# A change to a kernel

A Trainium2 kernel in raw Bass. Each change is traced through the code before it is run; then its result is given, and at the end why.

## The inputs

From the reference program:

~~~python
kernel_name = 'mk_cond_seq_d2_seqx_r2_87fb6e'
~~~

The reference program's inputs, by name, type and shape:

~~~text
x: float32 [8, 512, 512]
cond_2048: float32 [8, 1024]
mask_BxSx1_fk1: float32 [8, 512, 1]
mask_BxS_ik0: int32 [8, 512]
L0_cond_ln_w: float32 [512]
L0_cond_ln_b: float32 [512]
L0_cond_Wq: float32 [512, 512]
L0_cond_bq: float32 [512]
L0_cond_Wk: float32 [512, 512]
L0_cond_bk: float32 [512]
L0_cond_Wv: float32 [512, 512]
L0_cond_bv: float32 [512]
L0_cond_W_emb: float32 [1024, 1024]
L0_cond_b_emb: float32 [1024]
L0_cond_ln2_w: float32 [512]
L0_cond_ln2_b: float32 [512]
L0_cond_W_out: float32 [512, 512]
L0_cond_b_out: float32 [512]
L1_cond_norm_scale: float32 [512]
L1_cond_norm_bias: float32 [512]
L1_cond_Wq: float32 [512, 512]
L1_cond_bq: float32 [512]
L1_cond_Wk: float32 [512, 512]
L1_cond_bk: float32 [512]
L1_cond_Wv: float32 [512, 512]
L1_cond_bv: float32 [512]
L1_cond_film_emb_W: float32 [1024, 1024]
L1_cond_film_emb_b: float32 [1024]
L1_cond_film_norm_scale: float32 [512]
L1_cond_film_norm_bias: float32 [512]
L1_cond_film_out_W: float32 [512, 512]
L1_cond_film_out_b: float32 [512]
~~~

## The kernel

This version passes the check below. Parts that the changes do not touch are left out, as marked.

~~~python
from contextlib import ExitStack
import concourse.bass as bass
from concourse import mybir
P = 128
LAYERS = 2
B, S, D, E = 8, 512, 512, 1024
T = S // P
C = D // P
KE = E // P
UNITS = LAYERS * B
LAST = UNITS - 1
HEADS = (8, 16)
EPS = 1e-5
RING = 6
HALF = P // 2
UP = 2.0**13
# ... lines 17 to 22 left out
EXP_BITS = 0x7F800000
# ... lines 24 to 26 left out
I32 = mybir.dt.int32
# ... lines 28 to 30 left out
LN_W, LN_B, B_K, LN2_W, LN2_B, B_EMB = 0, 4, 8, 12, 16, 20
COLS = 28
V_BOUND, FILM = 4, 5
XR = 4
K_, V_, Q_, O_ = range(4)
PREPARED = ((K_, Q_, V_, O_), (K_, V_, Q_, O_))
# ... lines 37 to 40 left out
def tiles_of(name, unit, which=range(4)):
# ... lines 42 to 55 left out
def bank_of(name, i, unit):
    if name in "VQ":
        name = "first" if (name == "V") != (unit in Q_FIRST) else "second"
    elif name == "O" and unit >= LAST - 1:
# ... lines 60 to 70 left out
        for before in reversed(PLACES[:here]):
# ... lines 72 to 76 left out
def build(nc, x_d, emb_d, mask0_d, mask1_d, w_d, bias_d, wemb_d, cols_d, ident_d, blocks_d, out_d):
    with ExitStack() as ctx:
        def sb(name, shape, dt):
            return ctx.enter_context(nc.sbuf_tensor("sb_" + name, shape, dt))
        def sem(name):
            return ctx.enter_context(nc.semaphore(name))
# ... lines 83 to 109 left out
        cols = sb("cols", [P, LAYERS, COLS], F32)
# ... lines 111 to 124 left out
        ln_up = sb("ln_up", [P, LAYERS, 4, C], F32)
        peak_all = sb("peak_all", [P, LAYERS, 8], F32)
        scale_up = sb("scale_up", [P, LAYERS, 8], F32)
        scale_down = sb("scale_down", [P, LAYERS, 8], F32)
# ... lines 129 to 166 left out
        def y_at(t):
            at = t % 2 * C * HALF
            return ring_banks[:, BANKS["Y"][t // 2 * 2]:BANKS["Y"][t // 2 * 2] + 2, at:at + C * HALF]
# ... lines 170 to 193 left out
        film_part = [slice(c * 32, c * 32 + 32) for c in range(C)]
# ... lines 195 to 202 left out
        def xu(u):
            at = u % XR * T
            return x[:, at:at + T, :]
        def xt(u, t):
            return x[:, u % XR * T + t, :]
        w_hi = ([w[:] for w in w_hi0], [w_hi1[:, m] for m in range(3)] + [w_hi0[K_][:]])
        w_lo = ([w[:] for w in w_lo0], [w_lo1[:, m] for m in range(3)] + [w_lo0[K_][:]])
# ... lines 210 to 215 left out
        def sum_at(n):
            return film_ps[:, 2 * P + n:2 * P + n + 1]
        def tanh_at(unit, t):
            return tanh[:, t % 2, :] if unit == LAST else (att_ps[:].rearrange("p c n -> p (c n)"), film_ps[:])[t % 2]
        shift_ps = {(0, K_): ring[4], (0, Q_): ring[5]}
        def shift_at(layer, m):
            return shift_ps.get((layer, m), att_ps[:].rearrange("p c n -> p (c n)"))
        def shift_rows(layer, m):
            if layer == 0:
                return tanh[:, 0] if m == V_ else rows_now[:, int(m == Q_)]
            return rows_now[:, 0]
        x0_loaded = [sem(f"x0_loaded{t}") for t in range(T)]
        x_loaded = [sem(f"x_loaded{i}") for i in range(XR)]
        emb_loaded, cols_loaded, ident_loaded, blocks_loaded = sem("emb_loaded"), sem("cols_loaded"), sem("ident_loaded"), sem("blocks_loaded")
        v_column_loaded, mask_stored = sem("v_column_loaded"), sem("mask_stored")
        row_bias_loaded = [sem(f"row_bias_loaded{i}") for i in range(LAYERS)]
        wk_loaded = [sem(f"wk_loaded{c}") for c in range(C)]
        w_loaded = [sem(f"w_loaded{i}") for i in range(4)]
        film_w_loaded = [[sem(f"film_w_loaded{i}{j}") for j in range(2)] for i in range(LAYERS)]
        film_stored, rows_loaded = sem("film_stored"), sem("rows_loaded")
        first_rows_spread, first_rows_ready, v_bias_up = sem("first_rows_spread"), sem("first_rows_ready"), sem("v_bias_up")
        mask_loaded, mask_rows_loaded, out_stored = sem("mask_loaded"), sem("mask_rows_loaded"), sem("out_stored")
        mask0_loaded, mask0_ready, mask1_rows_loaded = sem("mask0_loaded"), sem("mask0_ready"), sem("mask1_rows_loaded")
        done = {name: sem("pe_" + name) for name in ("K", "V", "Q", "O", "Y")}
# ... lines 240 to 246 stand in the diff
        mask_ready, mask_scale_ready, mask_cols_ready = sem("mask_ready"), sem("mask_scale_ready"), sem("mask_cols_ready")
        v_masked, v_hi_ready, v_lo_ready = sem("v_masked"), sem("v_hi_ready"), sem("v_lo_ready")
        v_full = sem("v_full")
        last_v_low, v_bias_loaded = sem("last_v_low"), sem("v_bias_loaded")
        late_qt_hi, late_qt_lo = sem("late_qt_hi"), sem("late_qt_lo")
        turn_allowed = sem("turn_allowed")
        k_hi_ready, k_lo_ready, q_hi_ready, q_lo_ready = sem("k_hi_ready"), sem("k_lo_ready"), sem("q_hi_ready"), sem("q_lo_ready")
        kt_hi_ready, kt_lo_ready, qt_hi_ready, qt_lo_ready = (
            sem("kt_hi_ready"), sem("kt_lo_ready"), sem("qt_hi_ready"), sem("qt_lo_ready"))
        k_top_ready, k_shift_ready, k_exp, k_sum_scaled, k_recip_ready = (
            sem("k_top_ready"), sem("k_shift_ready"), sem("k_exp"), sem("k_sum_scaled"), sem("k_recip_ready"))
        q_max_ready, q_centred, q_exp, q_summed, q_sum_scaled, q_recip_ready = (
            sem("q_max_ready"), sem("q_centred"), sem("q_exp"), sem("q_summed"), sem("q_sum_scaled"), sem("q_recip_ready"))
        x_stats_ready, x_mv_ready, x_var_ready, x_rstd_ready, x_affine_ready = (
            sem("x_stats_ready"), sem("x_mv_ready"), sem("x_var_ready"), sem("x_rstd_ready"), sem("x_affine_ready"))
        x_summed, x_minus_ready, x_squared = sem("x_summed"), sem("x_minus_ready"), sem("x_squared")
        xh_ready, xp_hi_ready, xp_lo_ready = sem("xh_ready"), sem("xp_hi_ready"), sem("xp_lo_ready")
        x0_hi_ready, x0_lo_ready, xt_hi_ready, xt_lo_ready = sem("x0_hi_ready"), sem("x0_lo_ready"), sem("xt_hi_ready"), sem("xt_lo_ready")
        y_stats_ready, y_mv_ready, y_var_ready, y_rstd_ready = (
            sem("y_stats_ready"), sem("y_mv_ready"), sem("y_var_ready"), sem("y_rstd_ready"))
        y_scaled, z_ready, tanh_ready, h_ready = sem("y_scaled"), sem("z_ready"), sem("tanh_ready"), sem("h_ready")
        h_hi_ready, h_lo_ready, ht_hi_ready, ht_lo_ready = sem("h_hi_ready"), sem("h_lo_ready"), sem("ht_hi_ready"), sem("ht_lo_ready")
        x_biased, o_scaled, x_added = sem("x_biased"), sem("o_scaled"), sem("x_added")
        w_peak, w_scale_ready, w_scaled, w_hi_ready = sem("w_peak"), sem("w_scale_ready"), sem("w_scaled"), sem("w_hi_ready")
# ... lines 271 to 273 left out
        consts_ready, emb_tanh_ready, emb_ready = sem("consts_ready"), sem("emb_tanh_ready"), sem("emb_ready")
        dve_chain = sem("dve_chain")
        def prepared(layer, m):
            return 4 * layer + PREPARED[layer].index(m) + 1
# ... lines 278 to 287 left out
        def _(sp):
# ... lines 289 to 294 left out
            def load_w(layer, m):
# ... lines 296 to 301 left out
                if (layer, m) == (0, K_):
                    for c in range(C):
                        sp.dma_start(stages[0][K_][:, c, :], w_d[0][K_][c * P:c * P + P, :]).then_inc(wk_loaded[c], 16)
# ... lines 305 to 319 left out
            def store_table(layer):
                sp.wait_ge(film_ready, layer + 1)
# ... lines 322 to 325 left out
            def turn(out, source, ready, value, turned):
                sp.wait_ge(ready, value)
                sp.sem_inc(turn_allowed, 1)
                sp.dma_start_transpose(out, source).then_inc(turned, 16)
# ... lines 330 to 344 left out
            def turn_x(u, j):
# ... lines 346 to 349 left out
                for out, source, ready, turned in ((xt_hi, flat_x[0], xp_hi_ready, xt_hi_ready), (xt_lo, flat_x[1], xp_lo_ready, xt_lo_ready)):
                    turn(out[:, 2 * j:2 * j + 2].rearrange("p t c m -> p (t c) m"), source[:, 2 * j * D:2 * (j + 1) * D],
# ... lines 352 to 371 left out
            def step(u):
# ... lines 373 to 378 left out
                elif u < LAST - 1:
# ... lines 380 to 385 left out
                if u == PREP - 1:
                    sp.wait_ge(o0_ready, 1)
                    load_w(1, K_)
                elif u == PREP:
                    sp.wait_ge(film_half, 4)
                    load_w(1, V_)
                elif u == PREP + 2:
                    sp.wait_ge(w_ready[1], 1)
                    load_w(1, Q_)
                elif u == PREP + 3:
# ... lines 396 to 412 left out
            load_w(0, K_)
            load_w(0, Q_)
            sp.dma_start(mask_add[:, 0, :], mask0_d[0:1, :].broadcast_to([P, S])).then_inc(mask0_loaded, 16)
            load_w(0, V_)
# ... lines 417 to 427 left out
            for u in range(1, UNITS):
                step(u)
# ... lines 430 to 436 left out
        def _(pe):
            def take_bank(name, i, unit):
# ... lines 439 to 443 left out
                elif unit == 0 and name == "K":
                    pe.wait_ge(x0_lo_ready, i + 1)
                elif unit == 0 and name == "Q":
                    pe.wait_ge(shift_folded, folded(0, (K_, Q_)[i]))
                return bank(name, i, unit)
            def product(out, pairs, at=()):
                for n, (lhs, rhs) in enumerate(pairs):
                    for place, other in at:
# ... lines 452 to 457 left out
            def first_keys():
                hi, lo = w_hi[0][K_], w_lo[0][K_]
# ... lines 460 to 469 left out
                sum_w(0, Q_)
# ... lines 471 to 474 left out
                for i in range(C):
# ... lines 476 to 480 left out
                    if i == 1:
                        shift_sums(0, K_)
                shift_sums(0, Q_)
                shift_parts(0, V_)
                sum_w(0, V_)
            def project_keys(u, tiles=range(C), between=lambda i: None):
                hi, lo = w_hi[layer_of(u)][K_], w_lo[layer_of(u)][K_]
                for i in tiles:
                    f = slice(i * P, i * P + P)
# ... lines 490 to 493 left out
            def keys_of_first_half(u, i):
                hi, lo = w_hi[layer_of(u)][K_], w_lo[layer_of(u)][K_]
# ... lines 496 to 498 left out
                f = slice(i * P, i * P + P)
# ... lines 500 to 502 left out
            def keys_by_halves(u):
                hi, lo = w_hi[layer_of(u)][K_], w_lo[layer_of(u)][K_]
# ... lines 505 to 509 left out
                for i in range(2):
                    f = slice(i * P, i * P + P)
# ... lines 512 to 515 left out
                for i in range(2):
                    f = slice(i * P, i * P + P)
# ... lines 518 to 520 left out
            def project_tokens(name, unit, m, a_hi, a_lo, tiles=range(T), between=lambda i: None, at=()):
                hi, lo = w_hi[layer_of(unit)][m], w_lo[layer_of(unit)][m]
                for i in tiles:
                    out = take_bank(name, i, unit)
                    product(out, split_pairs(lambda c: a_hi[:, i, c, :], lambda c: a_lo[:, i, c, :],
                                             lambda c: hi[:, c, :], lambda c: lo[:, c, :]), at).then_inc(done[name], 1)
                    between(i)
            def output(unit, tiles=range(T), between=lambda i: None, at=()):
                project_tokens("O", unit, O_, ht_hi, ht_lo, tiles, between, at)
            def ln2_in_rows():
                pe.wait_ge(cols_loaded, 16)
                for layer in range(LAYERS):
                    for n, at in enumerate((LN2_W, LN2_B)):
                        for c in range(C):
                            column = cols[:, layer, at + c:at + c + 1].broadcast_to([P, 32])
# ... lines 536 to 538 left out
            def film_product(layer, half):
# ... lines 540 to 545 left out
                for c in range(C):
                    at = B_EMB + C * half + c
                    nc.tensor.matmul(out[film_part[c], :], cols[:, layer, at:at + 1].broadcast_to([P, 32]), ident[:], start=True, stop=False)
# ... lines 549 to 553 left out
            def bound_film(layer):
                pe.wait_ge(film_peak, layer + 1)
                nc.tensor.matmul(sum_at(FILM), ones[:], peak[:, layer, FILM:FILM + 1], start=True, stop=True).then_inc(film_bounded, 1)
            def first_rows():
                pe.wait_ge(film_ready, 1)
                pe.wait_ge(v_biased, 4)
                for c in range(C):
                    at = c % 2 * 2 * P
                    last = nc.tensor.matmul(ring[4 + c // 2][:, at:at + 2 * P], ident[:, 32 * c:32 * c + 1].broadcast_to([P, P]),
                                            film[:].rearrange("p n e -> p (n e)"), start=True, stop=True)
                last.then_inc(first_rows_spread, 1)
            def sum_w(layer, m):
                pe.wait_ge(w_peak, prepared(layer, m))
                if prepared(layer, m) > 1:
                    pe.wait_ge(w_scale_ready, prepared(layer, m) - 1)
                if m == V_:
                    nc.tensor.matmul(sum_at(V_BOUND), ones[:], peak[:, layer, V_BOUND:V_BOUND + 1], start=True, stop=True)
                nc.tensor.matmul(sum_at(m), ones[:], peak[:, layer, m:m + 1], start=True, stop=True).then_inc(w_summed, 1)
            def shift_parts(layer, m):
                if m != K_:
                    pe.wait_ge(w_loaded[m], 16 * (layer + 1))
                elif layer:
                    pe.wait_ge(w_loaded[K_], 16)
# ... lines 577 to 580 left out
                for c in range(C):
                    if (layer, m) == (0, K_):
                        pe.wait_ge(wk_loaded[c], 16)
                    column = cols[:, layer, LN_B + c:LN_B + c + 1].broadcast_to([P, 32])
                    last = nc.tensor.matmul(out[c * 32:c * 32 + 32, :], column, stages[layer][m][:, c, :], start=True, stop=True)
                last.then_inc(shift_part, 1)
            def shift_sums(layer, m):
                pe.wait_ge(shift_copied, folded(layer, m))
                out, rows = shift_at(layer, m), shift_rows(layer, m)
                if (layer, m) in ((0, K_), (1, K_), (1, V_)):
# ... lines 591 to 595 left out
            def pairs_of_heads(c, pairs):
                for n, (lhs, rhs) in enumerate(pairs):
                    for j in range(2):
                        g = slice(j * HALF, j * HALF + HALF)
                        last = nc.tensor.matmul(att_ps[g, c, g], lhs[:, g], rhs[:, g], start=(n == 0), stop=(n == len(pairs) - 1))
                return last
            def attention(u):
# ... lines 603 to 607 left out
                for c in range(C):
                    f = slice(c * P, c * P + P)
# ... lines 610 to 614 left out
            def first_attention():
                pe.wait_ge(kt_hi_ready, 16)
                pe.wait_ge(kt_lo_ready, 16)
                for tiles in (range(T - 1), (T - 1,)):
# ... lines 619 to 622 left out
                    for c in range(C):
                        f = slice(c * P, c * P + P)
                        for t in tiles:
                            pairs = ((tile(kt_hi, c, t), v_hi[:, t, f]), (tile(kt_hi, c, t), v_lo[:, t, f]), (tile(kt_lo, c, t), v_hi[:, t, f]))
                            for n, (lhs, rhs) in enumerate(pairs):
                                for j in range(2):
                                    g = slice(j * HALF, j * HALF + HALF)
# ... lines 630 to 632 left out
            def attend(u):
                pe.wait_ge(qt_hi_ready, 16 * (u + 1))
                if u not in Q_FIRST:
                    pe.wait_ge(att_lo_ready, att_count(u))
                for pair in ((0, 1), (2, 3)):
                    take_bank("Y", pair[0], u)
                    if u == LAST and pair[0] == 2:
                        pe.wait_ge(late_qt_hi, 16)
                    if u == 0 and pair[0] == 2:
                        pe.wait_ge(first_rows_ready, C)
                    for t in pair:
                        for c in range(C):
                            if u in Q_FIRST and t == 0:
                                pe.wait_ge(att_lo_ready, (att_count(u - 1) if u else 0) + c + 1)
                            for n, part in enumerate((att_hi, att_lo)):
                                for j in range(2):
                                    g = slice(j * HALF, j * HALF + HALF)
                                    nc.tensor.matmul(y_at(t)[:, j, c * HALF:c * HALF + HALF], tile(qt_hi, t, c)[g, :], part[g, c, g],
                                                     start=(t % 2 == c == n == 0), stop=False)
                    if pair[0] == 0:
                        pe.wait_ge(qt_lo_ready, 16 * (u + 1))
                    elif u == LAST:
                        pe.wait_ge(late_qt_lo, 16)
                    for t in pair:
                        for c in range(C):
                            for j in range(2):
                                g = slice(j * HALF, j * HALF + HALF)
                                last = nc.tensor.matmul(y_at(t)[:, j, c * HALF:c * HALF + HALF], tile(qt_lo, t, c)[g, :], att_hi[g, c, g],
                                                        start=False, stop=(t == pair[1] and c == C - 1))
                        last.then_inc(done["Y"], 1)
            def first_unit():
                def with_q(i):
                    if i == 1:
                        shift_sums(0, V_)
                        pe.wait_ge(w_scale_ready, prepared(0, V_))
# ... lines 668 to 673 left out
                project_tokens("V", 0, V_, xt_hi, xt_lo)
# ... lines 675 to 679 left out
                sum_w(0, O_)
                attend(0)
            def step(u):
                shifted = PREPARED[1][u - PREP] if PREP <= u < PREP + 3 else None
                def with_q(i):
                    if u == 1 and i >= 2:
                        film_product(1, i - 2)
                    if shifted is not None and i == 0:
                        pe.wait_ge(h_ready, 4 * u)
                        shift_parts(1, shifted)
                    elif shifted is not None and i == 2:
                        shift_sums(1, shifted)
                def with_o(i):
                    if u == 1 and i == 3:
                        bound_film(1)
                    if PREP <= u < PREP + 4 and i == 3:
                        sum_w(1, PREPARED[1][u - PREP])
# ... lines 697 to 702 left out
                project_tokens("V", u, V_, xt_hi, xt_lo)
                if u == B:
                    pe.wait_ge(w_ready[1], 3)
                project_tokens("Q", u, Q_, xt_hi, xt_lo, between=with_q)
                if shifted is not None:
                    pe.wait_ge(shift_folded, folded(1, shifted))
                pe.wait_ge(h_ready, 4 * u)
                attention(u)
                if u == 1:
                    pe.wait_ge(o0_ready, 1)
                if u == B + 1:
                    pe.wait_ge(w_ready[1], 4)
                pe.wait_ge(ht_hi_ready, 16 * u)
                pe.wait_ge(ht_lo_ready, 16 * u)
                output(u - 1, between=with_o)
                attend(u)
            def last_unit(u):
                keys_by_halves(u)
                project_keys(u, (2, 3))
                project_tokens("Q", u, Q_, xt_hi, xt_lo)
                project_tokens("V", u, V_, xt_hi, xt_lo)
                pe.wait_ge(ht_hi_ready, 16 * u)
                pe.wait_ge(ht_lo_ready, 16 * u)
# ... lines 726 to 733 stand in the diff
                out = (att_ps[:].rearrange("p c n -> p (c n)"), film_ps[:])[t % 2]
                if t < 2:
                    pe.wait_ge(att_ready, att_count(LAST))
                    pe.wait_ge(h_ready, 4 * LAST)
                else:
                    pe.wait_ge(h_lo_ready, 4 * LAST + t - 1)
                pe.wait_ge(h_ready, 4 * LAST + t + 1)
                for c in range(C):
                    last = nc.tensor.transpose(out[:, c * P:c * P + P], kt_or_y[:, t, c * P:c * P + P], ident[:])
                last.then_inc(h_turned, 1)
            def last_output(t, at=()):
                pe.wait_ge(h_hi_ready, 4 * LAST + t + 1)
                pe.wait_ge(h_lo_ready, 4 * LAST + t + 1)
                output(LAST, (t,), at=at)
            pe.wait_ge(ident_loaded, 16)
            pe.wait_ge(mask_rows_loaded, 16)
            nc.tensor.transpose(att_ps[:, 0, 0:B * T], mask_rows[0], ident[0:B * T, 0:B * T]).then_inc(mask_turned, 1)
# ... lines 751 to 763 stand in the diff
            for u in range(1, LAST):
                step(u)
            last_unit(LAST)
            last_output(0, ((6, lambda: turn_h(1)),))
            last_output(1, ((7, lambda: turn_h(2)),))
            last_output(2, ((7, lambda: turn_h(3)),))
            last_output(3)
        @block.vector
        def _(dve):
            links = [0]
            def link(ins):
                links[0] += 1
                ins.then_inc(dve_chain, 1)
                dve.wait_ge(dve_chain, links[0])
# ... lines 778 to 787 stand in the diff
                rows = row_peak[:, layer, m, :]
                if (layer, m) != (0, K_):
                    if m == K_:
                        dve.wait_ge(w_loaded[m], 16)
                    else:
                        dve.wait_ge(w_loaded[m], (64 if m == O_ else 16) * (layer + 1))
                    link(nc.vector.tensor_reduce(rows, stages[layer][m][:], AX_X, ALU.max, apply_absolute_value=True))
                if (layer, m) == (0, V_):
                    link(nc.vector.tensor_tensor(bias_rows[:], rows, ln_bias_abs[:], ALU.mult))
                    link(nc.vector.tensor_reduce(bias_row_sum[:], bias_rows[:], AX_X, ALU.add))
                if m != O_:
                    link(nc.vector.tensor_tensor(rows, rows, ln_abs[:, layer, :], ALU.mult))
                link(nc.vector.tensor_reduce(at, rows, AX_X, ALU.max))
                if m == V_:
                    bound = peak[:, layer, V_BOUND:V_BOUND + 1]
                    link(nc.vector.tensor_reduce(bound, rows, AX_X, ALU.add))
                    if layer == 0:
                        link(nc.vector.tensor_scalar(bound, bound, NORM_MAX, bias_row_sum[:], ALU.mult, ALU.add))
                    else:
                        link(nc.vector.tensor_scalar(bound, bound, NORM_MAX, None, ALU.mult))
                        top = film_tops[:, 0:1]
                        link(nc.vector.tensor_reduce(top, v_column[:], AX_X, ALU.max, apply_absolute_value=True))
                        link(nc.vector.tensor_tensor(bound, bound, top, ALU.add))
                nc.vector.tensor_scalar(at, at, TINY, None, ALU.max).then_inc(w_peak, 1)
            def first_row_peak(c):
                dve.wait_ge(wk_loaded[c], 16)
# ... lines 814 to 838 stand in the diff
            def fold(layer, m):
                dve.wait_ge(shift_summed, folded(layer, m))
                columns = shift_at(layer, m)[:, 0:C]
                if m == K_:
                    bias, shift = cols[:, layer, B_K:B_K + C], columns
                elif layer and m == V_:
                    dve.wait_ge(v_column_loaded, 16)
                    bias, shift = v_column[:], columns
                else:
                    dve.wait_ge(row_bias_loaded[layer], 32)
                    bias, shift = (bias_q[layer] if m == Q_ else bias_v)[:], shift_at(layer, m)
                if (layer, m) == (0, V_):
                    dve.wait_ge(v_bias_up, 1)
                    nc.vector.scalar_tensor_tensor(out=bias, in0=shift, scalar=scale_up[:, 0, V_BOUND:V_BOUND + 1], in1=bias, op0=ALU.mult,
                                                   op1=ALU.add).then_inc(shift_folded, 1)
                    dve.wait_ge(shift_folded, folded(0, V_))
                    return
                nc.vector.tensor_tensor(bias, shift, bias, ALU.add).then_inc(shift_folded, 1)
                dve.wait_ge(shift_folded, folded(layer, m))
# ... lines 858 to 864 stand in the diff
                link(nc.vector.tensor_scalar(v_column_up[:], v_column[:], up, ONE, ALU.mult, ALU.mult))
            def first_x_low(t):
                dve.wait_ge(x0_hi_ready, t + 1)
                nc.vector.tensor_tensor(xt_lo[:, t], ring[t].rearrange("p (c m) -> p c m", c=C), xt_hi[:, t], ALU.subtract
                                        ).then_inc(x0_lo_ready, 1)
            def split_low(m):
                for c in range(C):
                    dve.wait_ge(w_hi_ready, 4 * prepared(0, m) - C + c + 1)
                    nc.vector.scalar_tensor_tensor(out=w_lo[0][m][:, c, :], in0=stages[0][m][:, c, :], scalar=ln_up[:, 0, m, c:c + 1],
                                                   in1=w_hi[0][m][:, c, :], op0=ALU.mult, op1=ALU.subtract).then_inc(w_ready[0], 1)
            def rows_of_film(layer):
                dve.wait_ge(film_half, 2 * layer + 2)
                dve.wait_ge(ln2_ready, 1)
                if layer:
                    dve.wait_ge(film_stored, 64)
                for n in range(2):
                    link(nc.vector.scalar_tensor_tensor(out=film[:, n, :], in0=film_at(0), scalar=1.0, in1=ln2_rows[:, layer, n, :],
                                                        op0=ALU.add, op1=ALU.mult))
                link(nc.vector.tensor_tensor(film[:, 1, :], film_at(1), film[:, 1, :], ALU.add))
            def find_film_peak(layer):
                link(nc.vector.tensor_reduce(film_tops[:], film[:], AX_X, ALU.max, apply_absolute_value=True))
                at = peak[:, layer, FILM:FILM + 1]
                link(nc.vector.scalar_tensor_tensor(out=at, in0=film_tops[:, 0:1], scalar=NORM_MAX, in1=film_tops[:, 1:2],
                                                    op0=ALU.mult, op1=ALU.add))
# ... lines 889 to 897 stand in the diff
            def output_scale(layer):
                link(nc.vector.tensor_tensor(down_o[:, layer:layer + 1], scale_down[:, layer, O_:O_ + 1],
                                             scale_down[:, layer, FILM:FILM + 1], ALU.mult))
            def x_statistics(pair):
                lo, hi = 2 * pair, 2 * pair + 2
                for t in range(lo, hi):
                    dve.wait_ge(x0_loaded[t], 16)
                    nc.vector.bn_stats(x_stats[:, t, :], xt(0, t)).then_inc(x_stats_ready, 1)
                wait_here(x_stats_ready, hi, 4)
                for t in range(lo, hi):
                    nc.vector.bn_aggr(x_mean_var[:, t, :], x_stats[:, t, :]).then_inc(x_mv_ready, 1)
                dve.wait_ge(x_mv_ready, hi)
                nc.vector.tensor_scalar(x_var[:, lo:hi], x_mean_var[:, lo:hi, 1], EPS, X_UP**-2, ALU.add, ALU.mult).then_inc(x_var_ready, 1)
            def x_affine(pair):
                lo, hi = 2 * pair, 2 * pair + 2
                dve.wait_ge(x_rstd_ready, pair + 1)
                nc.vector.scalar_tensor_tensor(out=x_add[:, lo:hi], in0=x_mean_var[:, lo:hi, 0], scalar=-1.0, in1=x_rstd[:, lo:hi],
                                               op0=ALU.mult, op1=ALU.mult).then_inc(x_affine_ready, 1)
            def masked_keys(u, i):
                if u:
                    dve.wait_ge(mask_loaded, 16 * u)
                else:
                    dve.wait_ge(mask0_ready, 1)
                wait_here(done["K"], 4 * u + i + 1, i)
                nc.vector.tensor_tensor_reduce(k_or_qt[:, i, :], bank("K", i, u), mask_add[:, u % 2, :], scale_down[:, layer_of(u), K_:K_ + 1],
                                               -3.4e38, ALU.add, ALU.max, k_max[:, i:i + 1]).then_inc(k_masked, 1)
            def key_shift(u):
                bias_k = cols[:, layer_of(u), B_K:B_K + C]
# ... lines 926 to 941 left out
            def values(u, t):
                layer = layer_of(u)
                dve.wait_ge(done["V"], 4 * u + t + 1)
                down = scale_down[:, layer, V_:V_ + 1]
# ... lines 946 to 963 left out
            def queries(u, t):
# ... lines 965 to 967 left out
                nc.vector.scalar_tensor_tensor(out=here, in0=here, scalar=scale_down[:, layer, Q_:Q_ + 1],
# ... lines 969 to 990 left out
            def query_sums(u, tiles=range(T)):
                layer, heads = layer_of(u), HEADS[layer_of(u)]
                for t in tiles:
                    dve.wait_ge(q_exp, 4 * u + t + 1)
                    nc.vector.tensor_reduce(q_sum[:, t, 0:heads], by_head(q[:, t, :], u), AX_X, ALU.add).then_inc(q_summed, 1)
# ... lines 996 to 1006 left out
            def residual(unit, t):
                layer = layer_of(unit)
                dve.wait_ge(x_biased, 4 * (unit + 1))
                dve.wait_ge(done["O"], 4 * unit + t + 1)
                nc.vector.scalar_tensor_tensor(out=xt(unit, t), in0=bank("O", t, unit), scalar=down_o[:, layer:layer + 1],
                                               in1=xt(unit, t), op0=ALU.mult, op1=ALU.add).then_inc(x_new, 1)
# ... lines 1013 to 1076 left out
            def first_unit():
                find_peak(0, Q_)
                dve.wait_ge(emb_loaded, 16)
                link(nc.vector.tensor_scalar(emb_half, emb, 0.5, None, ALU.mult))
# ... lines 1081 to 1084 left out
                link(nc.vector.tensor_reduce(v_bound[:, 0:1], bias_v[:], AX_X, ALU.max, apply_absolute_value=True))
                find_scale(0, Q_)
                split_low(K_)
                find_peak(0, V_)
                fold(0, K_)
                masked_keys(0, 0)
                masked_keys(0, 1)
                masked_keys(0, 2)
                masked_keys(0, 3)
                key_shift(0)
                fold(0, Q_)
                find_scale(0, V_)
                key_sums(0)
                queries(0, 0)
                split_low(V_)
                for i in range(C):
                    low_keys(0, i)
                fold(0, V_)
                queries(0, 1)
                queries(0, 2)
                values(0, 0)
                queries(0, 3)
                values(0, 1)
                rows_of_film(0)
                find_film_peak(0)
                values(0, 2)
                find_peak(0, O_)
# ... lines 1112 to 1120 stand in the diff
                    output_scale(0)
                attended_all(0, scales_of_output)
            def second_keys_beside_h():
                masked_keys(1, 0)
                masked_keys(1, 1)
                affine(0, 0)
                masked_keys(1, 2)
                masked_keys(1, 3)
                key_shift(1)
                for t in range(1, T):
                    affine(0, t)
                gate(0, 0)
                key_sums(1)
                gate(0, 1)
                values(1, 0)
                values(1, 1)
                for i in range(C):
                    low_keys(1, i)
                gate(0, 2)
                gate(0, 3)
            def step(u):
                prepares = PREPARED[1][u - PREP] if PREP <= u < PREP + 4 else None
                if u == 1:
                    second_keys_beside_h()
# ... lines 1145 to 1153 left out
                query_sums(u)
                query_recip(u)
                for t in range(T):
                    residual(u - 1, t)
                    if u == 1 and t == 1:
                        rows_of_film(1)
                        find_film_peak(1)
                    elif prepares is not None and t == 1:
                        find_peak(1, prepares)
                if prepares is not None:
                    find_scale(1, prepares)
                attended_all(u)
                if prepares == O_:
                    output_scale(1)
                    v_scales(1)
                if u == 1:
                    film_scales(1)
            def last_unit(u):
                keys_beside_h(u)
                for t in range(T):
                    queries(u, t)
                values(u, 2)
                values(u, 3)
                query_sums(u)
# ... lines 1178 to 1184 stand in the diff
                nc.vector.memset(spare[:, 6:7], 0.0).then_inc(h_up_ready, 1)
            def last_h_low(t):
                dve.wait_ge(h_hi_ready, 4 * LAST + t + 1)
                nc.vector.scalar_tensor_tensor(out=ht_lo[:, t], in0=turned_h(t), scalar=h_up[:], in1=ht_hi[:, t], op0=ALU.mult,
                                               op1=ALU.subtract).then_inc(h_lo_ready, 1)
            def tail():
                for t in range(T):
                    attended(LAST, t)
                    y_statistics(LAST, t)
                    y_moments(LAST, (t,))
# ... lines 1195 to 1200 stand in the diff
                residual(LAST, 3)
            nc.vector.memset(minus_half[:], -0.5).then_inc(consts_ready, 1)
            nc.vector.memset(ones[:], 1.0).then_inc(consts_ready, 1)
            link(nc.vector.memset(ln_one[:], LN_ONE))
            link(nc.vector.memset(emb_wide[:], 0.0))
            x_statistics(0)
            dve.wait_ge(cols_loaded, 16)
            for layer in range(LAYERS):
                link(nc.vector.tensor_reduce(ln_abs[:, layer, :], cols[:, layer, LN_W:LN_W + C].unsqueeze(2), AX_X, ALU.max,
                                             apply_absolute_value=True))
            link(nc.vector.tensor_reduce(ln_bias_abs[:], cols[:, 0, LN_B:LN_B + C].unsqueeze(2), AX_X, ALU.max, apply_absolute_value=True))
            x_affine(0)
            x_statistics(1)
            first_row_peak(0)
            x_affine(1)
            for c in range(1, C):
                first_row_peak(c)
            find_peak(0, K_)
            dve.wait_ge(mask_turned, 1)
            nc.vector.tensor_copy(mask_cols[:], att_ps[:, 0, 0:B * T]).then_inc(mask_cols_ready, 1)
            first_x_low(0)
            find_scale(0, K_)
            for t in range(1, T):
                first_x_low(t)
            first_unit()
            for u in range(1, LAST):
                step(u)
# ... lines 1228 to 1230 left out
        def _(act):
            def scale_of(layer, m, c):
                return scale_up[:, layer, m:m + 1] if m == O_ else ln_up[:, layer, m, c:c + 1]
            def split_high(m):
                act.wait_ge(w_scale_ready, prepared(0, m))
                for c in range(C):
                    nc.scalar.activation(w_hi[0][m][:, c, :], stages[0][m][:, c, :], ACT.Copy, scale=scale_of(0, m, c)).then_inc(w_hi_ready, 1)
            def scale_and_split(layer, m):
                act.wait_ge(w_scale_ready, prepared(layer, m))
# ... lines 1240 to 1243 left out
                n = 0 if (layer, m) == (0, Q_) else 4 * (prepared(layer, m) - 3)
# ... lines 1245 to 1308 left out
            def tanh_of(unit, t):
# ... lines 1310 to 1313 left out
                elif t == 0:
                    act.wait_ge(att_ready, att_count(unit))
                elif unit == 0 or PREP <= unit < PREP + 4:
                    act.wait_ge(w_scale_ready, 4 + (unit - PREP + 1 if unit else 0))
                elif unit == 1:
                    act.wait_ge(film_ready, 2)
                nc.scalar.activation(tanh_at(unit, t), y_of(unit)[:, t, :], ACT.Tanh, scale=scale_down[:, layer, FILM:FILM + 1]
# ... lines 1321 to 1326 left out
            def high_h(unit, t):
# ... lines 1328 to 1330 left out
                elif t == 0:
                    act.wait_ge(x_squared, 8)
                nc.scalar.copy(hp_hi[:, t, :], y_of(unit)[:, t, :]).then_inc(h_hi_ready, 1)
            def high_values(u, tiles):
# ... lines 1335 to 1340 left out
                for t in tiles:
                    if u == LAST and t < 2:
                        act.wait_ge(done["V"], 4 * u + t + 1)
                        nc.scalar.activation(v_of(u)[:, t, :], bank("V", t, u), ACT.Copy, scale=scale_down[:, layer, V_:V_ + 1]
# ... lines 1345 to 1347 left out
                    elif layer:
                        act.wait_ge(done["V"], 4 * u + t + 1)
                        nc.scalar.activation(v_hi[:, t, :], bank("V", t, u), ACT.Copy, scale=scale_down[:, layer, V_:V_ + 1]
# ... lines 1351 to 1360 left out
            def exponent_of_queries(u, t):
# ... lines 1362 to 1364 left out
                elif u:
# ... lines 1366 to 1398 left out
            def copy_first_rows():
                act.wait_ge(first_rows_spread, 1)
                out = rows_now[:].rearrange("p n (j c e) -> p n j c e", j=2, c=C)
                for c in range(C):
                    at = c % 2 * 2 * P
                    nc.scalar.copy(out[:, :, :, c, :], ring[4 + c // 2][:, at:at + 2 * P].rearrange("p (n j e) -> p n j e", n=2, j=2)
                                   ).then_inc(first_rows_ready, 1)
            def first_unit():
                copy_shift(0, K_)
# ... lines 1408 to 1413 left out
                copy_shift(0, V_)
                for i in range(C):
                    exponent_of_keys(0, i)
                act.wait_ge(w_scale_ready, prepared(0, V_))
                nc.scalar.activation(bias_v[:], bias_v[:], ACT.Copy, scale=scale_up[:, 0, V_BOUND:V_BOUND + 1]).then_inc(v_bias_up, 1)
                split_high(V_)
# ... lines 1420 to 1439 left out
            def step(u):
# ... lines 1441 to 1447 left out
                if prepares is not None:
# ... lines 1449 to 1454 left out
                elif u == B:
# ... lines 1456 to 1482 left out
            act.dma_start(cols[:], cols_d).then_inc(cols_loaded, 16)
            act.dma_start(mask_rows[0], mask0_d.rearrange("b (t p) -> (b t) p", p=P)).then_inc(mask_rows_loaded, 16)
            act.dma_start(emb, emb_d).then_inc(emb_loaded, 16)
            act.dma_start(mask_rows[1].bitcast(I32), mask1_d.rearrange("b (t p) -> (b t) p", p=P)).then_inc(mask1_rows_loaded, 16)
            act.wait_ge(consts_ready, 1)
# ... lines 1488 to 1496 left out
            split_high(K_)
# ... lines 1498 to 1502 left out
            for u in range(1, LAST):
                step(u)
# ... lines 1505 to 1519 left out
        def _(pool):
            def mask_terms_of(layer):
# ... lines 1522 to 1524 left out
                else:
                    pool.wait_ge(mask1_rows_loaded, 16)
                    nc.gpsimd.tensor_scalar(mask_terms[1], mask_rows[1].bitcast(I32), 1.0, MASKED_OUT, ALU.is_equal, ALU.mult
# ... lines 1528 to 1531 left out
            def first_x_power(pair):
                at = slice(2 * pair, 2 * pair + 2)
                pool.wait_ge(x_var_ready, pair + 1)
                nc.gpsimd.tensor_tensor(x_rstd[:, at], x_var[:, at], minus_half[:, at], ALU.pow).then_inc(x_rstd_ready, 1)
# ... lines 1536 to 1544 left out
            def y_power(unit, pair):
                pool.wait_ge(y_var_ready, 2 * unit + pair + 1)
                at = slice(2 * pair, 2 * pair + 2)
                nc.gpsimd.tensor_tensor(y_rstd[:, at], y_var[:, at], minus_half[:, at], ALU.pow).then_inc(y_rstd_ready, 1)
# ... lines 1549 to 1584 left out
            def low_weight(layer, m, ready):
                for c in range(C):
                    pool.wait_ge(w_hi_ready, 4 * prepared(layer, m) - C + c + 1)
                    last = nc.gpsimd.tensor_tensor(w_lo[layer][m][:, c, :], stages[layer][m][:, c, :], w_hi[layer][m][:, c, :], ALU.subtract)
                last.then_inc(ready, 1)
            def first_unit():
# ... lines 1591 to 1595 left out
                pool.wait_ge(shift_summed, folded(0, V_))
# ... lines 1597 to 1601 left out
            def step(u):
# ... lines 1603 to 1628 left out
                elif u == B:
# ... lines 1630 to 1653 left out
            pool.wait_ge(consts_ready, 1)
# ... lines 1655 to 1662 left out
            for u in range(1, LAST):
                step(u)
# ... lines 1665 to 1682 left out
def kernel(**inputs):
# ... lines 1684 to 1692 left out
    arrays = {
        "x": a["x"], "mask0": mask0, "mask1": mask1,
        "emb": np.ascontiguousarray(by_partition(a["cond_2048"], KE).transpose(0, 2, 1)),
        "cols": np.stack([np.concatenate([by_partition(a[n], a[n].size // P) for n in names], 1) for names in _COLS], 1),
# ... lines 1697 to 1706 left out
    build(nc, ap["x"], ap["emb"], ap["mask0"], ap["mask1"],
          [[ap[n] for n in names] for names in _W], [[ap[n] for n in names] for names in _ROWS],
          [ap[n] for n in _WEMB], ap["cols"], ap["ident"], ap["blocks"], out)
    r = run_bass_kernel_spmd(nc, [arrays], core_ids=[0])
    return r.results[0]["out_0"]
~~~

## The check

Each version is built for the chip and then run in the instruction-level simulator with its race detector on. The run must end, and the outputs must be finite and agree with the reference within bounds. A version can fail by a data race, a semaphore race, a deadlock, NaN or inf, wrong values, a read of memory that it has not written, or a refusal by the build. The simulator fills memory that was never written with NaN and refuses most reads of bytes that still belong to an earlier tile.

## Change 1, to the kernel above

~~~diff
--- before.py
+++ after.py
@@ -240,7 +240,7 @@
         x0_turned, h_turned, att_summed = sem("x0_turned"), sem("h_turned"), sem("att_summed")
         w_summed, mask_turned = sem("w_summed"), sem("mask_turned")
         film_half, ln2_turned, ln2_ready = sem("film_half"), sem("ln2_turned"), sem("ln2_ready")
-        film_peak, film_bounded, film_scaled, film_ready = sem("film_peak"), sem("film_bounded"), sem("film_scaled"), sem("film_ready")
+        film_peak, film_bounded, film_ready = sem("film_peak"), sem("film_bounded"), sem("film_ready")
         shift_part, shift_copied, shift_summed, shift_folded = sem("shift_part"), sem("shift_copied"), sem("shift_summed"), sem("shift_folded")
         k_masked, v_biased, q_biased, x_new, y_ready = sem("k_masked"), sem("v_biased"), sem("q_biased"), sem("x_new"), sem("y_ready")
         att_ready, att_hi_ready, att_lo_ready = sem("att_ready"), sem("att_hi_ready"), sem("att_lo_ready")
@@ -726,8 +726,7 @@
                 output(u - 1, (0,))
                 pe.wait_ge(h_ready, 4 * u)
                 attention(u)
-                output(u - 1, (1,))
-                attend(u)
+                output(u - 1, (1,), at=((8, lambda: attend(u)),))
                 output(u - 1, (2,))
                 output(u - 1, (3,), at=((4, lambda: turn_h(0)),))
             def turn_h(t):
@@ -751,13 +750,12 @@
             for t in range(T):
                 if t == 2:
                     ln2_in_rows()
-                elif t == 3:
-                    pe.wait_ge(consts_ready, 2)
-                    sum_w(0, K_)
                 pe.wait_ge(xh_ready, t + 1)
                 for c in range(C):
                     turned = nc.tensor.transpose(ring[t][:, c * P:c * P + P], k_or_qt[:, t, c * P:c * P + P], ident[:])
                 turned.then_inc(x0_turned, 1)
+            pe.wait_ge(consts_ready, 2)
+            sum_w(0, K_)
             shift_parts(0, K_)
             pe.wait_ge(mask_cols_ready, 1)
             first_unit()
@@ -778,10 +776,15 @@
             def wait_here(semaphore, value, word):
                 dve.wait_ge(semaphore, value)
                 nc.vector.memset(spare[:, word:word + 1], 0.0)
-            def power(layer, n, end=None, step=1):
+            def power(source, layer, n, end=None, step=1):
                 at = (slice(None), layer, slice(n, n + 1 if end is None else end, step))
-                link(nc.vector.tensor_scalar(scale_down[at].bitcast(I32), peak_all[at].bitcast(I32), EXP_BITS, None, ALU.bitwise_and))
-                link(nc.vector.tensor_scalar(scale_up[at].bitcast(I32), scale_down[at].bitcast(I32), EXP_BITS, None, ALU.bitwise_xor))
+                bits = source.bitcast(I32)
+                nc.vector.tensor_scalar(scale_up[at].bitcast(I32), bits, EXP_BITS, EXP_BITS, ALU.bitwise_and, ALU.bitwise_xor
+                                        ).then_inc(dve_chain, 1)
+                links[0] += 1
+                link(nc.vector.tensor_scalar(scale_down[at].bitcast(I32), bits, EXP_BITS, None, ALU.bitwise_and))
+            def power_up(layer, n, end=None, step=1):
+                at = (slice(None), layer, slice(n, n + 1 if end is None else end, step))
                 link(nc.vector.tensor_scalar(scale_up[at], scale_up[at], UP, None, ALU.mult))
             def find_peak(layer, m):
                 at = peak[:, layer, m:m + 1]
@@ -814,25 +817,32 @@
                 link(nc.vector.tensor_reduce(row_peak[:, 0, K_, c:c + 1], stages[0][K_][:, c:c + 1, :], AX_X, ALU.max, apply_absolute_value=True))
             def find_scale(layer, m):
                 dve.wait_ge(w_summed, prepared(layer, m))
-                link(nc.vector.tensor_copy(peak_all[:, layer, m:m + 1], sum_at(m)))
                 up, down = scale_up[:, layer, m:m + 1], scale_down[:, layer, m:m + 1]
+                weighted = lambda: nc.vector.tensor_scalar(ln_up[:, layer, m, :], cols[:, layer, LN_W:LN_W + C], up, UP, ALU.mult, ALU.mult
+                                                           ).then_inc(w_scale_ready, 1)
                 if (layer, m) == (0, V_):
+                    nc.vector.tensor_copy(peak_all[:, 0, V_:V_ + 1], sum_at(V_)).then_inc(dve_chain, 1)
+                    links[0] += 1
                     link(nc.vector.tensor_scalar(peak_all[:, 0, V_BOUND:V_BOUND + 1], sum_at(V_BOUND), v_bound[:, 0:1], TINY, ALU.add, ALU.max))
-                    power(0, V_, V_BOUND + 1, V_BOUND - V_)
+                    power(peak_all[:, 0, V_:V_BOUND + 1:V_BOUND - V_], 0, V_, V_BOUND + 1, V_BOUND - V_)
+                    weighted()
+                    dve.wait_ge(w_scale_ready, prepared(0, V_))
+                    power_up(0, V_, V_BOUND + 1, V_BOUND - V_)
                     v_up = scale_up[:, 0, V_BOUND:V_BOUND + 1]
-                    nc.vector.tensor_scalar(ln_up[:, 0, V_, :], cols[:, 0, LN_W:LN_W + C], up, None, ALU.mult).then_inc(w_scale_ready, 1)
                     link(nc.vector.tensor_scalar(down, down, v_up, 0.5 / UP / X_UP, ALU.mult, ALU.mult))
                     link(nc.vector.tensor_copy(y_up[:, 0:1], v_up))
                     return
                 if m == V_:
                     link(nc.vector.tensor_copy(v_bound[:, layer:layer + 1], sum_at(V_BOUND)))
-                power(layer, m)
+                power(sum_at(m), layer, m)
                 if m == O_:
+                    power_up(layer, m)
                     nc.vector.tensor_scalar(down, down, 0.5 / UP, None, ALU.mult).then_inc(w_scale_ready, 1)
                     dve.wait_ge(w_scale_ready, prepared(layer, m))
                 else:
-                    nc.vector.tensor_scalar(ln_up[:, layer, m, :], cols[:, layer, LN_W:LN_W + C], up, None, ALU.mult
-                                            ).then_inc(w_scale_ready, 1)
+                    weighted()
+                    dve.wait_ge(w_scale_ready, prepared(layer, m))
+                    power_up(layer, m)
                     link(nc.vector.tensor_scalar(down, down, 0.5 / UP / X_UP, None, ALU.mult))
                 if (layer, m) == (0, K_):
                     nc.vector.tensor_scalar(mask_scale[:], up, X_UP * MASK_ADD, None, ALU.mult).then_inc(mask_scale_ready, 1)
@@ -858,7 +868,8 @@
             def v_scales(layer):
                 bound = peak_all[:, layer, V_BOUND:V_BOUND + 1]
                 link(nc.vector.tensor_scalar(bound, v_bound[:, layer:layer + 1], TINY, None, ALU.max))
-                power(layer, V_BOUND)
+                power(bound, layer, V_BOUND)
+                power_up(layer, V_BOUND)
                 up, down = scale_up[:, layer, V_BOUND:V_BOUND + 1], scale_down[:, layer, V_:V_ + 1]
                 link(nc.vector.tensor_scalar(down, down, up, None, ALU.mult))
                 link(nc.vector.tensor_copy(y_up[:, layer:layer + 1], up))
@@ -889,9 +900,8 @@
                 nc.vector.tensor_scalar(at, at, TINY, None, ALU.max).then_inc(film_peak, 1)
             def film_scales(layer):
                 dve.wait_ge(film_bounded, layer + 1)
-                nc.vector.tensor_copy(peak_all[:, layer, FILM:FILM + 1], sum_at(FILM)).then_inc(film_scaled, 1)
-                dve.wait_ge(film_scaled, layer + 1)
-                power(layer, FILM)
+                power(sum_at(FILM), layer, FILM)
+                power_up(layer, FILM)
                 nc.vector.tensor_scalar(film[:], film[:], scale_up[:, layer, FILM:FILM + 1], 0.5, ALU.mult, ALU.mult).then_inc(film_ready, 1)
                 down = scale_down[:, layer, FILM:FILM + 1]
                 link(nc.vector.tensor_scalar(down, down, 0.5 / UP, None, ALU.mult))
@@ -1112,9 +1122,10 @@
                 values(0, 3)
                 film_scales(0)
                 last_value_low()
+                query_sums(0, (0,))
                 dve.wait_ge(blocks_loaded, 16)
                 mask_attention(0)
-                query_sums(0)
+                query_sums(0, (1, 2, 3))
                 query_recip(0)
                 def scales_of_output():
                     find_scale(0, O_)
@@ -1178,7 +1189,6 @@
                 mask_attention(u)
                 query_recip(u)
                 residual(u - 1, 0)
-                residual(u - 1, 1)
                 down = scale_down[:, 1, FILM:FILM + 1]
                 link(nc.vector.tensor_scalar(z_down[:], down, 2.0, None, ALU.mult))
                 link(nc.vector.tensor_scalar(h_up[:], scale_up[:, 1, FILM:FILM + 1], 1.0, None, ALU.mult))
@@ -1195,6 +1205,8 @@
                     centre(LAST, t)
                     if t:
                         last_h_low(t - 1)
+                    else:
+                        residual(LAST - 1, 1)
                     affine(LAST, t)
                 last_h_low(3)
                 residual(LAST, 2)
~~~

### Trace

1. Diff, in order.
- The semaphore `film_scaled` is dropped.
- PE `last_unit`: `attend(u)` moves into output tile 1 of unit LAST-1, at place 8 of its products.
- PE start: `sum_w(0, K_)` moves from before the fourth turn of x to after it.
- DVE `power`: takes a `source`, fuses and/xor into `scale_up`, then writes `scale_down`. The multiply by UP becomes `power_up`.
- `find_scale`: reads `sum_at(m)` in PSUM directly, except for (0, V_). `weighted()` raises `w_scale_ready`, and outside O_ `power_up` comes after it.
- `v_scales`, `film_scales`: `power` plus `power_up`. The film copy out of PSUM is gone.
- `query_sums(0, ...)` is split around `mask_attention(0)`.
- `residual(LAST-1, 1)` moves into `tail`, after `centre(LAST, 0)`.

2. `film_scaled`. Its printed increment and its wait both sit in `film_scales`, and both are removed. `power(sum_at(FILM), ...)` follows `dve.wait_ge(film_bounded, layer + 1)`, which the bound's matmul raises itself. No printed line still uses the name.

3. Fused `power`. Are the values the same? Old: down = p & E, up = down ^ E. New: up = (p & E) ^ E, down = p & E. These are equal bit for bit. The first instruction raises `dve_chain` with no wait, and the second reads only `bits` and writes only `scale_down`. The closing `link` waits for links+2, so both have ended. The chain is incremented by DVE alone, and both increments are counted in `links[0]`.

4. Operands. `sum_at(m).bitcast(I32)` is a [P,1] fp32 PSUM view read at 4 bytes, and the Trainium skill's PSUM page allows VectorE to read any dtype at a multiple of its element size. There is one tensor input and the output is in SBUF. For (0, V_), `peak_all[:, 0, 1:5:3]` names words 1 and 4, and `scale_up[at]` names the same two. Both words are written before `power`: the copy raises the chain, the next link waits for both. Legal, and nothing is read early.

5. Does PE write the `film_ps` bank while DVE now reads it twice? The next `sum_w` has `pe.wait_ge(w_scale_ready, prepared(layer, m) - 1)`, and that count is raised by `weighted()` or the O_ line, after the linked PSUM reads. That closes it for the sums. Other writers of the bank, such as `film_product`, have waits in left-out lines.

6. Values of `weighted`. For layer 0, m = K_: up holds 2^k, ln_up = LN_W·2^k·2^13. The old form was LN_W·(2^k·2^13). Powers of two make these equal short of overflow. DVE then waits `prepared(0, K_)` before `power_up` overwrites the `up` that `weighted` read, so there is no hazard within DVE. `mask_scale` is computed from `up` after `power_up`, so it keeps the factor.

7. `power_up` outside O_ now runs after the increment of `w_scale_ready`. Who else reads `scale_up` behind that semaphore? On ACT, `scale_of` returns `scale_up[:, layer, m:m + 1] if m == O_ else ln_up[...]`. For O_, `power_up` precedes the increment. For K_, Q_ and V_ weights, ACT reads `ln_up`, which is complete. The weights are closed.

8. The V bias is the other reader. ACT `first_unit` has `act.wait_ge(w_scale_ready, prepared(0, V_))` and then `nc.scalar.activation(bias_v[:], bias_v[:], ACT.Copy, scale=scale_up[:, 0, V_BOUND:V_BOUND + 1])`. PREPARED[0] = (K_, Q_, V_, O_), so the wait is for 3. In DVE's (0, V_) branch the order is now: `power` writes `scale_up` words 1 and 4 without UP, `weighted()` raises `w_scale_ready` to 3, DVE waits for 3, then `power_up(0, V_, V_BOUND + 1, 3)` rewrites words 1 and 4 times 2^13. At value 3, ACT may read word 4 while DVE writes it. In the old code `power` included the UP multiply, linked, before the increment to 3.

9. Could something earlier on ACT order the read behind `power_up`? ACT runs `copy_shift(0, V_)` and the four `exponent_of_keys(0, i)` before it. On DVE the key work that feeds exponents is `masked_keys` and `key_shift(0)`, which precede `find_scale(0, V_)`. `key_sums(0)` follows it and consumes exponents. PE's `shift_parts(0, V_)` comes at the end of `first_keys`. The bodies of `exponent_of_keys` and `copy_shift` are left out, but no printed DVE event between `power_up(0, ...)` and this read is awaited by ACT. In the other direction, DVE waits for `v_bias_up` only in `fold(0, V_)`, well after `power_up`. So neither read-before-write nor write-before-read is ordered.

10. Effect on values. If ACT reads early, `bias_v` is scaled 2^13 too small while `fold(0, V_)` scales the shift with the full `scale_up`, so the bias would be almost lost. If it reads late, the values are right. Either way the accesses are unordered, and the race detector sees a read and a write of the same four bytes per partition.

11. Moved `sum_w(0, K_)`: it needs `w_peak` 1, raised by `find_peak(0, K_)`, and `consts_ready` 2, raised at the start. DVE runs `first_x_low(0)` before `find_scale(0, K_)`; the x turns are all issued before the sum, so no cycle appears in printed lines.

12. Split `query_sums(0, (0,))` writes `q_sum` of tile 0 after `q_exp` 1; the increments of `q_summed` keep the order 1 to 4. It needs nothing from `mask_attention`.

13. `attend(u)` inside tile 1: three split pairs by four c give 12 products, so place 8 exists. Its waits are on `qt_*` and `att_lo_ready`, fed by `attention(u)` issued before. `residual(LAST-1, 1)` now waits behind `attended(LAST, 0)`, which needs `done["Y"]`; `attend` issues that without needing `done["O"]` of tile 1 in printed lines. `take_bank("Y", ...)` is mostly left out, so whether it awaits that residual cannot be read.

14. Weighing. Step 8 is a missing order on every schedule and comes in unit 0, far ahead of anything in the last unit. The numeric error of step 10 depends on timing, while the unordered access does not. The forecast is that the race detector will report a data race on `scale_up[:, 0, V_BOUND]` between DVE's `power_up` and ACT's scaling of `bias_v`.

Verdict before the run: it fails with a data race (chance of passing: 5 in 100).

### Result

The version failed with a data race.

~~~text
RaceCondition: Single-core race (core 0)
READ(sb_scale_up) without proper synchronization with prior op WRITE(sb_scale_up) which is DVE instruction #85, but this READ is only synchronized with DVE instructions through #84.
Prior Instruction I-8408 : DVE TensorScalarPtr wait:S[w_scale_ready]>=3 out=[dt.float32@sb_scale_up_set+1:[[16, 128], [3, 2]]] in=[dt.float32@sb_scale_up_set+1:[[16, 128], [3, 2]], 8192] op0=AluOpType.mult reverse0=False op1=AluOpType.bypass reverse1=False apply_transpose=False is_tensor_scalar_addr=False is_scalar_tensor_tensor=False is_tensor_tensor_scan=False negate_second_output=False  update:S[dve_chain]++1
Current Instruction I-11163 : ACT Activation wait:S[w_scale_ready]>=3 out=[dt.float32@sb_bias_v_set:[[512, 128], [1, 512]]] in=[dt.float32@sb_bias_v_set:[[512, 128], [1, 512]], 0, dt.float32@sb_scale_up_set+4:[[16, 128], [1, 1]], 0] func=ActivationFunctionType.Copy  update:S[v_bias_up]++1
~~~

## Trying a fix

Step 8 found it: DVE instruction #85 is `power_up`, writing `scale_up` words 1 and 4 times 8192; ACT reads word 4 into `bias_v` after `w_scale_ready` 3, covering only #84, `weighted()`. The repair tried here finishes word 4 before that increment; word 1 may follow.

~~~diff
--- before.py
+++ after.py
@@ -826,7 +826,8 @@
                     link(nc.vector.tensor_scalar(peak_all[:, 0, V_BOUND:V_BOUND + 1], sum_at(V_BOUND), v_bound[:, 0:1], TINY, ALU.add, ALU.max))
                     power(peak_all[:, 0, V_:V_BOUND + 1:V_BOUND - V_], 0, V_, V_BOUND + 1, V_BOUND - V_)
+                    power_up(0, V_BOUND)
                     weighted()
                     dve.wait_ge(w_scale_ready, prepared(0, V_))
-                    power_up(0, V_, V_BOUND + 1, V_BOUND - V_)
+                    power_up(0, V_)
                     v_up = scale_up[:, 0, V_BOUND:V_BOUND + 1]
                     link(nc.vector.tensor_scalar(down, down, v_up, 0.5 / UP / X_UP, ALU.mult, ALU.mult))
~~~

The linked `power_up(0, V_BOUND)` now ends before `weighted()` raises `w_scale_ready` to 3, so ACT reads a finished word 4. `weighted()` still reads word 1 without UP and applies it once. The later write touches word 1 only, and every added link is counted. The main risk is a second fault hidden until now: `attend(u)` inside the output tile, or the residual moved into `tail`, whose bank waits are left out. A pass is more likely than not. Chance of passing: 78 in 100.

The patched version passed the check.

The pass confirms that ordering word 4's multiply before the increment to 3 cures this fault (not run on a chip). The order is no wider than needed: word 1 is still multiplied afterwards. It costs one more linked DVE multiply and, for `V_BOUND` alone, gives up the late `power_up`. The feared second fault did not show. No run tested the moved `attend(u)` or the moved residual alone. No other printed place needs mending.

## Why change 1 failed

A semaphore raised before a write does not publish that write. The rule comes from the message and the code. Before the change, `power` held the linked UP multiply and the increment came after it, which protected the bias read.

The Trainium skill's architecture page says engines run in parallel and are ordered only by semaphores. A chip could therefore read the bound's scale without its 2^13 and scale the bias too small (not run).

The trace in hindsight. The forecast of the trace was right, and steps 7 and 8 decided it. Step 9 left the hidden bodies of `exponent_of_keys` and `copy_shift` open. The message settles that nothing in them ordered the read behind DVE #85. Step 10's numeric damage was not run.

Step 13's list of waits is incomplete: for `u == LAST` the printed `attend` also waits for `late_qt_hi` and `late_qt_lo`. Steps 5 and 13 rested partly on left-out lines. The 12 products in step 13 also assume the unseen `split_pairs`. The patched version keeps the moved `attend`, the moved `sum_w(0, K_)`, the split `query_sums` and the direct PSUM reads, so the check found no fault in those together.

To carry over. When a producer's last write to a buffer is moved past a semaphore increment, list every reader released by that count, including per-partition scale operands for other tensors. Here the V weights read only `ln_up`, but the V bias read `scale_up` behind the same value.
